# A change to a kernel

A Trainium2 kernel in raw Bass. Each change is traced through the code before it is run; then its result is given, and at the end why.

## The inputs

From the reference program:

~~~python
kernel_name = 'mk_gps_d1_gnn_r8_c8af1e'
~~~

The reference program's inputs, by name, type and shape:

~~~text
x: float32 [8192, 512]
src: int32 [131072]
dst: int32 [131072]
edge_weight: float32 [131072]
L0_gnn_weight: float32 [512, 512]
L0_mix_Wqkv: float32 [512, 1536]
L0_mix_bqkv: float32 [1536]
L0_mix_Pmat: float32 [64, 256]
L0_mix_Wproj: float32 [512, 512]
L0_mix_bproj: float32 [512]
L0_mix_W1: float32 [512, 1024]
L0_mix_b1: float32 [1024]
L0_mix_W2: float32 [1024, 512]
L0_mix_b2: float32 [512]
L0_mix_g1: float32 [512]
L0_mix_be1: float32 [512]
L0_mix_g2: float32 [512]
L0_mix_be2: float32 [512]
L0_ffn_W1: float32 [512, 512]
L0_ffn_b1: float32 [512]
L0_ffn_W2: float32 [512, 512]
L0_ffn_b2: float32 [512]
~~~

## The kernel

This version passes the check below. Parts that the changes do not touch are left out, as marked.

~~~python
import concourse.bass as bass
from concourse import mybir
from contextlib import ExitStack
F32 = mybir.dt.float32
F16 = mybir.dt.float16
I32 = mybir.dt.int32
ALU = mybir.AluOpType
ACT = mybir.ActivationFunctionType
X = mybir.AxisListType.X
P = 128
N, D, E = 8192, 512, 131072
KB = D // P
HEADS, DH, NF = 8, 64, 256
PAIRS = HEADS // 2
HID = 1024
JB = HID // P
EPS = 1e-5
KSUM_EPS = 1e-6
NT = 4
CT = NT * P
CHUNKS = N // CT
# ... lines 22 to 27 stand in the diff
BLOCKS = N // LANES
COLS = E // P
SORT_COLS = 4
CCOLS = COLS // CHUNKS
# ... lines 32 to 36 left out
YR = 4
GS = 4
AR = 8
TILES = E // P + BLOCKS
SUPERS = TILES // SUP
SEG = -(-SUPERS // (CHUNKS - B1))
# ... lines 43 to 46 left out
MMB = 4
# ... lines 48 to 54 left out
def order_of(uses):
    return {u: k for k, u in enumerate(uses)}
def some(name, n=4):
    return [(name, k) for k in range(n)]
# ... lines 59 to 99 stand in the diff
    h_d = nc.dram_tensor("h_d", (N, 2 * D), F16).ap()
    y_d = nc.dram_tensor("y_d", (N, D), F32).ap()
# ... lines 102 to 105 left out
    rows = lambda a: a.rearrange("(c t p) d -> p c t d", p=P, t=NT)
# ... lines 107 to 109 left out
    with ExitStack() as ctx:
        def sb(name, shape, dt=F32):
            return ctx.enter_context(nc.sbuf_tensor(name, shape, dt))
        def sem(name):
            return ctx.enter_context(nc.semaphore(name))
        def layer(area, size):
            at = [0]
            def lay(*shape, dt=F32):
                n = 1
                for s in shape:
                    n *= s
                words = n if dt != F16 else n // 2
                a = area[:, at[0]:at[0] + words]
                at[0] += words
                assert at[0] <= size, at[0]
                if dt != F32:
                    a = a.bitcast(dt)
                names = "abcde"[:len(shape)]
                if len(shape) > 1:
                    a = a.rearrange(f"p ({' '.join(names)}) -> p {' '.join(names)}", **dict(zip(names, shape)))
                return a
            return at, lay
        ident = sb("ident", [P, P])
        lane_ids = sb("lane_ids", [P, LANES])
# ... lines 134 to 138 left out
        pbd = sb("pbd", [P, 2, 2 * NF], F16)
        kv = sb("kv", [P, HEADS, 2, VW])
# ... lines 141 to 145 left out
        brow = sb("brow", [P, 2, D])
        bias_rows = sb("bias_rows", [34, D], F16)
        bv2, fb2r = bias_rows[0:2, :], bias_rows[32:34, :]
        minus = sb("minus", [34, P], F16)
        wproj_s = sb("wproj_s", [P, 2, KB, D], F16)
        w1_s = sb("w1_s", [P, 2, KB, HID], F16)
# ... lines 152 to 158 stand in the diff
        rec = edge[:, 0:3 * COLS].rearrange("p (c f) -> p c f", f=3)
        rec16 = edge[:, 0:3 * COLS].bitcast(F16).rearrange("p (c f) -> p c f", f=6)
        addr = edge[:, 3 * COLS:4 * COLS].bitcast(I32)
# ... lines 162 to 167 left out
        at, lay = layer(slots[:, :, :].rearrange("p t f -> p (t f)"), 3 * (TILES + 4))
# ... lines 169 to 172 left out
        at[0] = 0
        runs = lay(COLS); first_i = lay(COLS, dt=I32)
        ARENA = 29728
        arena = sb("arena", [P, ARENA])
        at, lay = layer(arena, ARENA)
# ... lines 178 to 186 left out
        first = lay(BLOCKS, CCOLS // 4, dt=F16)
        at[0] = WEIGHTS_END
# ... lines 189 to 198 left out
        lane_i = lay(LANES, dt=I32); blkid_i = lay(BLOCKS, SORT_COLS, dt=I32); blkid_f = lay(BLOCKS); row_f = lay(2)
        toti = lay(2, dt=I32); supn = lay(2); ends = lay(4)
# ... lines 201 to 210 stand in the diff
        at[0] = 0
        x2b = lay(YR, NT, D)
        at[0] += NT * D
# ... lines 214 to 221 left out
        f1_s = wproj_s
        f2_s = w1_s[:, :, :, :].rearrange("p h k n -> p (h k n)")[:, 0:2 * KB * D]\
# ... lines 224 to 232 stand in the diff
            tmp_made max_made exp_made kv_full kv_free rank_full rank_free addr_made scattered phase_done
# ... lines 234 to 240 stand in the diff
         x_loaded, xn_made, xn_stored, z_ready, z_made, first_loaded, q_stored, h_stored, mm_full, tr_full, hi_made, lo_made,
         tmp_made, max_made, exp_made, kv_full, kv_free, rank_full, rank_free, addr_made, scattered, phase_done,
# ... lines 243 to 249 stand in the diff
        out_stored = [sem(f"out_stored{s}") for s in range(YR)]
        agg_loaded = [sem(f"agg_loaded{s}") for s in range(2)]
# ... lines 252 to 256 left out
        def hold(eng, s, value):
            eng.wait_ge(s, value)
            eng.sem_inc(idle, 1)
        def b_val(i, key):
            return i * HL_B + (HL_B0 + HL_BT[key] + 1)
        def mm_a(i, key):
            return i * len(MM_A) + (MM_A[key] + 1)
        def mm_b(i, key):
            first = isinstance(i, int) and i == 0
            return MM_B0 + MM_B1[key] + 1 if first else i * len(MM_B) + (MM_BB + MM_B[key] + 1)
# ... lines 267 to 270 left out
        def bank_b(i, key):
            first = isinstance(i, int) and i == 0
            return mm_bank((MM_B1 if first else MM_B)[key])
# ... lines 274 to 283 left out
            def step(self, ins):
                ins.then_inc(dve_done, 1)
                self.n += 1
                return ins
            def value(self):
                if self.i is None:
                    return self.base + self.n
                return (self.i - self.first) * self.per + (self.base + self.n)
        block = ctx.enter_context(nc.Block())
        @block.sync
        def _(sp):
# ... lines 295 to 387 left out
            def flush(i, start, stop):
                if start == stop:
                    return
                with sp.Fori(start // AR, stop // AR) as r:
                    for a in range(AR):
                        s = (i - B1) * SEG + (r * AR + a)
                        hold(sp, acc_made, s + (ACC_CREDIT + 1))
                        up = sp.value_load(block_of[0:1, 0, bass.ds(s, 1)], min_val=0, max_val=2 * BLOCKS - 1)
                        down = sp.value_load(block_of[0:1, 1, bass.ds(s, 1)], min_val=0, max_val=2 * BLOCKS - 1)
                        for u, flagged in ((0, up), (1, down)):
                            with sp.If(flagged > BLOCKS - 1):
                                hold(sp, agg_stored[u], flagged * 16)
                                store_block(u, flagged, a)
                            with sp.If(flagged < BLOCKS):
# ... lines 402 to 408 stand in the diff
                load_q(i)
                flush(i, f2, f3)
# ... lines 411 to 416 left out
            def y_load(c):
                if c >= YR:
                    sp.wait_ge(out_stored[c % YR], 16 * (c // YR))
                sp.dma_start(x2b[:, c % YR, :, :], y_v[:, c, :, :]).then_inc(y_loaded[c % YR], 16)
# ... lines 421 to 424 left out
            def out_store(c):
                sp.wait_ge(out_made, NT * (c + 1))
                sp.dma_start(out_v[:, c, :, :], x2b[:, c % YR, :, :]).then_inc(out_stored[c % YR], 16)
            sp.wait_ge(qb_loaded, 16 * (CHUNKS + 1))
            sp.wait_ge(xnb_loaded, 16 * (CHUNKS + 1))
# ... lines 430 to 538 left out
        def _(act):
# ... lines 540 to 574 left out
            def a_chunk(i, par, last=False):
# ... lines 576 to 595 left out
                for h in range(PAIRS):
                    for t in range(NT):
                        m = NT * h + t
                        hold(act, max_made, i * MS + (m + 1))
                        for e in range(2):
                            ins = a.activation(kp[:, h % 2, t, e * NF:(e + 1) * NF],
                                               mm_bank(MM_A["e", m])[:, e * NF:(e + 1) * NF], ACT.Exp,
                                               bias=nmax[:, m, e:e + 1])
                        ins.then_inc(exp_made, 1)
                    if h == 0 and not first:
                        hold(act, h_stored, i * 16)
                    act.wait_ge(mm_full, mm_a(i, ("g", h)))
                    a.activation(hb[:, h, 0, :], mm_bank(MM_A["g", h]), ACT.Copy, scale=invs[:, par, h:h + 1])\
                        .then_inc(ga_hi, 1)
# ... lines 610 to 617 left out
            act.sem_inc(phase_done, 1)
            act.wait_ge(phase_done, 4)
# ... lines 620 to 647 stand in the diff
                        hold(act, lo_made, b_val(i, key))
                    elif not first:
                        hold(act, lo_made, b_val(i - 1, ("up", JB - MMB + u)))
# ... lines 651 to 657 stand in the diff
                    s = slot(KB + j)
                    act.wait_ge(mm_full, mm_b(i, ("up", j)))
                    both(s, gT[:, 0, j, :], bank_b(i, ("up", j)), ACT.Gelu, bias=b1c[:, j:j + 1], scale=1.0 / WS)
# ... lines 661 to 664 left out
            act.wait_ge(mm_full, MM_D0)
# ... lines 666 to 721 left out
        def _(dve):
            vec = nc.vector
            ch = Chain()
            def link(ins):
                ch.step(ins)
                hold(dve, dve_done, ch.value())
            def settle():
                hold(dve, dve_done, ch.value())
            norm_at = {}
            ROOT = 3 + 3 * 3
# ... lines 732 to 739 left out
            vec.tensor_copy(lane_ids[:, :], lane_i)
            vec.tensor_copy(block_ids[:, :, :], blkid_i)
            vec.tensor_copy(blkid_f, blkid_i[:, :, 0])
# ... lines 743 to 748 stand in the diff
            dve.wait_ge(zeroed, 16)
            link(vec.tensor_copy(bucket, srci))
# ... lines 751 to 765 left out
            vec.tensor_copy(be1_2[:, :, :], be1c[:, :].unsqueeze(2).broadcast_to([P, KB, 2])).then_inc(g1_made, 1)
            one_blocks(HIST_SPLIT, BLOCKS // OHB)
            def low(to, of, high, s, scale=WS):
                vec.scalar_tensor_tensor(to, of, scale, high, ALU.mult, ALU.subtract).then_inc(s, 1)
# ... lines 770 to 826 left out
            def root_part(p):
                if p:
                    hold(dve, dve_done, norm_at["root"])
                if p == 0:
                    ins = vec.tensor_scalar(vpe[:, :], mv[:, :, 1], EPS, None, ALU.add)
                elif p == 1:
                    ins = vec.tensor_scalar(guess[:, :], vpe[:, :].bitcast(I32), 1, None, ALU.logical_shift_right)
                elif p == 2:
                    ins = vec.tensor_scalar(rstd[:, :].bitcast(I32), guess[:, :], -1.0, float(0x5F3759DF),
                                            ALU.mult, ALU.add)
                elif p % 3 == 0:
                    ins = vec.scalar_tensor_tensor(half_vy[:, :], rstd[:, :], -0.5, rstd[:, :], ALU.mult, ALU.mult)
                elif p % 3 == 1:
                    ins = vec.tensor_tensor(half_vy[:, :], half_vy[:, :], vpe[:, :], ALU.mult)
                else:
                    ins = vec.scalar_tensor_tensor(rstd[:, :], half_vy[:, :], 1.5, rstd[:, :], ALU.add, ALU.mult)
                ch.step(ins)
                norm_at["root"] = ch.value()
# ... lines 845 to 904 left out
            def a_chunk(i, par, last=False):
# ... lines 906 to 912 left out
                def g_low(h):
                    hold(dve, ga_hi, i * NT + (h + 1))
                    vec.scalar_tensor_tensor(hb[:, h, 1, :], mm_bank(MM_A["g", h]), invs[:, par, h:h + 1],
                                             hb[:, h, 0, :], ALU.mult, ALU.subtract).then_inc(ga_lo, 1)
# ... lines 917 to 932 left out
                def maxima(h, t):
                    m = NT * h + t
                    hold(dve, mm_full, mm_a(i, ("e", m)))
                    vec.tensor_reduce(nmax[:, m, :], mm_bank(MM_A["e", m]).rearrange("p (e f) -> p e f", e=2),
# ... lines 937 to 947 stand in the diff
                            zt_low_a(i + 1, 1 - par, 2 * h - 4)
                            zt_low_a(i + 1, 1 - par, 2 * h - 3)
# ... lines 950 to 961 left out
                vec.scalar_tensor_tensor(addr[:, bass.ds(i * CCOLS, CCOLS)], posl, float(TILES), pos,
                                         ALU.mult, ALU.add).then_inc(addr_made, 1)
# ... lines 964 to 976 left out
            link(vec.tensor_scalar(kv[:, :, :, DH:VW], kv[:, :, :, DH:VW], KSUM_EPS, None, ALU.add))
# ... lines 978 to 983 stand in the diff
                    c = s * SUP + t
# ... lines 985 to 989 left out
            def seg_sum(i, k):
                s = (i - B1) * SEG + k
                hold(dve, seg_full, s + (SEG_CREDIT + 1))
                hold(dve, acc_saved, s + 1)
                hold(dve, acc_made, s + ACC_CREDIT)
                vec.scalar_tensor_tensor(acc[:, k % AR, :], acc[:, (k - 1) % AR, :], keep[:, bass.ds(s, 1)],
                                         ps[:, SEG0 + k % 2, :], ALU.mult, ALU.add).then_inc(acc_made, 1)
            def seg_oh(i, k):
                make_oh((i - B1) * SEG + (k + 2), k % 2)
# ... lines 999 to 1029 stand in the diff
                bank = mm_bank(t) if isinstance(i, int) and i == CHUNKS - 1 else mm_bank(MM_B["down", t])
                y = x1[:, t, :] if t < NT - 1 else y3
                vec.scalar_tensor_tensor(y, bank, 1.0 / WS, y, ALU.mult, ALU.add)\
                    .then_inc(y_made, 1)
# ... lines 1034 to 1041 left out
            def add_x(i, t):
# ... lines 1043 to 1045 left out
                vec.tensor_tensor(y, y, z2[:, t, :], ALU.add).then_inc(y0_made, 1)
            def b_chunk(i, count):
# ... lines 1048 to 1129 stand in the diff
                    for k in range(count_):
                        hold(dve, hi_made, b_val(i, (part, k)))
                        vec.tensor_tensor(to[:, 1, k, :], tmp_b[:, (u0 + k) % MMB, :], to[:, 0, k, :], ALU.subtract)\
# ... lines 1133 to 1140 stand in the diff
            dve.wait_ge(slots_loaded, 16)
            link(vec.memset(slots[:, TILES:TILES + 4, :], 0.0))
# ... lines 1143 to 1149 left out
            def take_x(c):
                dve.wait_ge(y_loaded[c % YR], 16 * (c // YR + 1))
                dve.wait_ge(agg_loaded[c % 2], 16 * (c // 2 + 1))
                for t in range(NT):
                    vec.scalar_tensor_tensor(x2b[:, c % YR, t, :], aggb[:, c % 2, t, :], 1.0, x2b[:, c % YR, t, :],
                                             ALU.mult, ALU.add, accum_out=total[:, t:t + 1]).then_inc(x2_made, 1)
# ... lines 1156 to 1219 left out
        def _(pe):
            mm, tr = nc.tensor.matmul, nc.tensor.transpose
            def mm3(bank, pairs, start=True):
                n = len(pairs) * len(PARTS)
                c = 0
                for lhs, rhs in pairs:
                    for p, q in PARTS:
                        ins = mm(bank, lhs[p], rhs[q], start=start and c == 0, stop=c == n - 1)
                        c += 1
                return ins
# ... lines 1230 to 1270 left out
            def transposes(bank, of, k):
                for t in range(NT):
                    last = tr(bank[:, t * P:(t + 1) * P], of[:, t, k * P:(k + 1) * P], ident[:, :])
                last.then_inc(tr_full, 1)
# ... lines 1275 to 1375 left out
            both = lambda w, *rest: [w[(slice(None), p) + rest] for p in range(2)]
            al = slice(None)
            def seg(i, k):
# ... lines 1379 to 1384 left out
                for c, (p, q) in enumerate(PARTS):
                    for u in range(SUP):
                        ins = mm(ps[u * LANES:(u + 1) * LANES, SEG0 + k % 2, :], oh[:, k % 2 * SUP + u, p, :],
# ... lines 1388 to 1493 stand in the diff
            b_chunk(CHUNKS - 1, SEG_LAST)
            pe.wait_ge(acc_made, SUPERS + ACC_CREDIT)
# ... lines 1496 to 1499 left out
            pe.wait_ge(lo_made, b_val(CHUNKS - 1, ("up", JB - 1)))
# ... lines 1501 to 1568 left out
~~~

## The check

Each version is built for the chip and then run in the instruction-level simulator with its race detector on. The run must end, and the outputs must be finite and agree with the reference within bounds. A version can fail by a data race, a semaphore race, a deadlock, NaN or inf, wrong values, a read of memory that it has not written, or a refusal by the build. The simulator fills memory that was never written with NaN and refuses most reads of bytes that still belong to an earlier tile.

## Change 1, to the kernel above

~~~diff
--- before.py
+++ after.py
@@ -22,6 +22,7 @@
 VW = DH + 1
 WS = 256.0
 FS = 2.0 ** 15
+MAX_SCALE = 64.0
 PARTS = ((0, 0), (0, 1), (1, 0))
 MS = NT * PAIRS
 LANES = 64
@@ -59,41 +60,37 @@
 MM_A = order_of(some("q") + some("k") + some("v")
                 + [u for h in range(PAIRS) for u in [("e", 4 * h + t) for t in range(NT)] + [("g", h)]])
 HL_B0 = 0
-B_STEPS = MS + 5
-DOWN_AT = (1, 2, 3, B_STEPS - 1)
+FU = MS
 def b_orders(first):
-    mm, tr = [], []
-    for n in range(B_STEPS):
-        if n < MS:
-            mm.append(("e", n))
-        if not first and n in DOWN_AT:
-            mm.append(("down", DOWN_AT.index(n)))
-        if 1 <= n <= MS:
-            tr.append(("q", n - 1))
-        if n >= 6 and (n - 6) % 4 == 0 and (n - 6) // 4 < NT:
-            tr.append(("att", (n - 6) // 4))
-        if n >= 7 and (n - 7) % 4 == 0 and (n - 7) // 4 < NT:
-            mm.append(("proj", (n - 7) // 4))
-    return order_of(mm + some("up", JB)), order_of(tr + some("h"))
-MM_B1, TR_B = b_orders(True)
-MM_B, _ = b_orders(False)
+    mm = []
+    for t in range(NT):
+        mm += [("e", PAIRS * t + h) for h in range(PAIRS)]
+        if not first and t < NT - 1:
+            mm.append(("down", t))
+    feature = lambda *units: [("f", 2 * u + e) for u in units for e in range(2)]
+    mm += feature(0, 1, 2, 3, 4) + [("a", 0)] + feature(5, 6) + [("a", 1)] + feature(7) + [("a", 2), ("a", 3)] + some("proj")
+    if not first:
+        mm.append(("down", NT - 1))
+    return order_of(mm + some("up", JB))
+MM_B1 = b_orders(True)
+MM_B = b_orders(False)
 HL_BT = order_of(some("att") + some("h") + some("up", JB))
 HL_B = len(HL_BT)
 MM_B0 = CHUNKS * len(MM_A)
 MM_BB = MM_B0 + len(MM_B1) - len(MM_B)
 MM_D0 = MM_BB + CHUNKS * len(MM_B)
-TR_B0 = 0
 for o in (MM_A, MM_B, MM_B1):
     assert not len(o) % MMB
+SEG_AT = ("d0 m0 d1 m1 d2 m2 m3 x f1 f3 n0 f4 f5 n1 f6 f7 n2 n3 p y h0 h1 h2 h3 u0 u1 u2 u3 u4 u5 u6 u7").split()
+SEG_FULL = (2, 1, 2, 1, 2, 1, 2, 1, 1, 1, 1, 1, 1, 1, 1, 1, 2, 2, 2, 2) + (1,) * (KB + JB)
+SEG_LESS = (0, 1, 0, 1, 0, 1, 1, 0, 1, 1, 1, 1, 1, 1, 1, 1, 2, 2, 0, 0) + (0,) * (KB + JB)
 def seg_plan(count):
-    plan = [2, 3, 3, 3, 2] + [1, 2, 1, 1] * 2 + [1] * 7 + [2] + [1] * KB + [0, 1] * (JB // 2)
-    if count < SEG:
-        plan = [0] * 6 + [1] * (B_STEPS - 7) + [2] + [0] * KB + [0] * JB
-        if count == 0:
-            plan = [0] * len(plan)
-    plan[6] += count - sum(plan)
-    assert sum(plan) == count and min(plan) >= 0
+    plan = dict(zip(SEG_AT, SEG_FULL if count == SEG else SEG_LESS if count else [0] * len(SEG_AT)))
+    assert sum(plan.values()) == count
     return plan
+def seg_before(count, place):
+    plan = seg_plan(count)
+    return sum(plan[p] for p in SEG_AT[:SEG_AT.index(place)])
 def build(nc, x, src, dst, ew, wgT, wqkv, bqkv, pmat, wproj, bproj, w1, b1, w2, b2, g1, be1, g2, be2,
           f1T, fb1, f2T, fb2, bqkv_c, out):
     xn_d = nc.dram_tensor("xn_d", (N, D), F32).ap()
@@ -152,7 +149,7 @@
         w2_s = sb("w2_s", [P, 2, JB, D], F16)
         stats = sb("stats", [P, NT, 6]); mv = sb("mv", [P, NT, 2]); rstd = sb("rstd", [P, NT]); shift = sb("shift", [P, NT])
         vpe = sb("vpe", [P, NT]); guess = sb("guess", [P, NT], I32); half_vy = sb("half_vy", [P, NT])
-        nmax = sb("nmax", [P, MS, 2]); rden = sb("rden", [P, MS, 2])
+        nmax = sb("nmax", [P, MS, 2]); rden = sb("rden", [P, PAIRS, 2 * NT]); row32 = sb("row32", [P, 1])
         total = sb("total", [P, NT]); nmean = sb("nmean", [P, 2, NT]); ssq = sb("ssq", [P, NT])
         rstd3 = sb("rstd3", [P, NT]); shift3 = sb("shift3", [P, NT])
         edge = sb("edge", [P, 4 * COLS])
@@ -201,10 +198,13 @@
         ones16 = lay(P, dt=F16); pick = lay(2 * P, dt=F16)
         at[0] = 0
         qTb = lay(2, 4, CT, dt=F16); xnb = lay(NT, D)
-        qp = lay(2, 2 * NF); qpT = lay(2, 4, P)
-        att = lay(2, D); attT = lay(2, 2, KB, P, dt=F16)
+        qpT0 = lay(4, CT); att = lay(2, NT * P); sel = lay(HEADS, P, dt=F16)
+        maxT = lay(CT, dt=F16); nm16 = lay(2, 4, 32, dt=F16); ident16 = lay(P, dt=F16); at[0] += P // 2
+        assert at[0] == YR * NT * D
         x1 = lay(NT, D); z2 = lay(NT, D)
         h2T = lay(2, KB, CT, dt=F16); gT = lay(2, JB, CT, dt=F16); tmp_b = lay(MMB, CT)
+        attT = h2T
+        qpT = (qpT0, tmp_b)
         oh = lay(2 * SUP, 2, LANES, dt=F16); lay(2 * SUP * LANES)
         acc = lay(AR, D); y3 = lay(D)
         ring = lay(GS, GT, 2 * D, dt=F16)
@@ -224,9 +224,9 @@
             .rearrange("p (h k n) -> p h k n", h=2, k=KB)
         ps = ctx.enter_context(nc.psum_tensor("ps", [P, 8, 512], F32))
         mm_bank = lambda u: ps[:, u % MMB, :]
-        TR0, KV_BANK, RANK_BANK, ATT_BANK, SEG0, COUNT_BANK = 4, 6, 7, 5, 6, 6
+        TR0, KV_BANK, RANK_BANK, ATT0, SEG0, COUNT_BANK = 4, 6, 7, 4, 6, 6
         F2_BANK, F1_BANK, Z3_BANK = 0, 4, 6
-        att_out = ps[:, ATT_BANK, 0:2 * VW].rearrange("p (h e) -> p h e", e=VW)
+        att_out = ps[:, ATT0:ATT0 + 2, 0:4 * VW].rearrange("p b (x e) -> p b x e", e=VW)
         names = """loaded_edges loaded_w loaded_w2 consts_made zeroed slots_cleared recs_loaded lanes_made recs_made scaled weights_high weights_low first_low
             counted onehot_made pe_setup dve_setup dve_done first_split first_stored setup_left
             x_loaded xn_made xn_stored z_ready z_made first_loaded q_stored h_stored mm_full tr_full hi_made lo_made
@@ -234,7 +234,7 @@
             slots_loaded idle qb_loaded xnb_loaded xb_made qpT_made att_full att_made x1_made z2_made y_made y_stored y3_stored
             brow_loaded oh_made seg_full acc_made acc_saved ffn_loaded tril_made ffn_high
             ffn_low xres_loaded y0_made x2_made mean_made sq_made norm_made z3_made zt_full zt_hi zt_lo f1_full g_tmp g_hi
-            g_lo f2_full out_made qk_hi qk_lo v_made ga_hi ga_lo za_full za_hi za_lo g1_made pe_bias""".split()
+            g_lo f2_full out_made qk_hi qk_lo v_made ga_hi ga_lo za_full za_hi za_lo g1_made pe_bias nm_made mt_full mt_made""".split()
         S = {n: sem(n) for n in names}
         (loaded_edges, loaded_w, loaded_w2, consts_made, zeroed, slots_cleared, recs_loaded, lanes_made, recs_made, scaled, weights_high, weights_low, first_low,
          counted, onehot_made, pe_setup, dve_setup, dve_done, first_split, first_stored, setup_left,
@@ -243,7 +243,7 @@
          slots_loaded, idle, qb_loaded, xnb_loaded, xb_made, qpT_made, att_full, att_made, x1_made, z2_made, y_made,
          y_stored, y3_stored, brow_loaded, oh_made, seg_full, acc_made, acc_saved, ffn_loaded, tril_made,
          ffn_high, ffn_low, xres_loaded, y0_made, x2_made, mean_made, sq_made, norm_made, z3_made, zt_full, zt_hi, zt_lo,
-         f1_full, g_tmp, g_hi, g_lo, f2_full, out_made, qk_hi, qk_lo, v_made, ga_hi, ga_lo, za_full, za_hi, za_lo, g1_made, pe_bias) = S.values()
+         f1_full, g_tmp, g_hi, g_lo, f2_full, out_made, qk_hi, qk_lo, v_made, ga_hi, ga_lo, za_full, za_hi, za_lo, g1_made, pe_bias, nm_made, mt_full, mt_made) = S.values()
         agg_stored = [sem(f"agg_stored{u}") for u in range(SUP)]
         gathered = [sem(f"gathered{s}") for s in range(GS)]
         y_loaded = [sem(f"y_loaded{s}") for s in range(YR)]
@@ -402,7 +402,7 @@
                                 hold(sp, agg_stored[u], flagged * 16 + AGG_CREDIT)
                         sp.sem_inc(acc_saved, 1)
             def b_chunk(i, count):
-                f1, f2, f3 = (sum(seg_plan(count)[0:n]) // AR * AR for n in (NT, MS, B_STEPS))
+                f1, f2, f3 = (seg_before(count, p) // AR * AR for p in ("m2", "f7", "p"))
                 flush(i, 0, f1)
                 store_y(i - 1)
                 flush(i, f1, f2)
@@ -620,28 +620,29 @@
             def both(t_slot, high, of, func, **kw):
                 a.activation(t_slot, of, func, **kw).then_inc(tmp_made, 1)
                 a.activation(high, of, func, **kw).then_inc(hi_made, 1)
+            def feature_exp(i, u):
+                h, fe = divmod(u, 4)
+                if h >= 2 and not fe:
+                    hold(act, att_full, i * PAIRS + (h - 1))
+                act.wait_ge(mm_full, mm_b(i, ("f", u)))
+                a.activation(qpT[h % 2][:, fe, :], bank_b(i, ("f", u)), ACT.Exp).then_inc(exp_made, 1)
+            def att_high(i, h):
+                act.wait_ge(mm_full, mm_b(i, ("a", h)))
+                a.activation(attT[:, 0, h, :], bank_b(i, ("a", h)), ACT.Copy).then_inc(hi_made, 1)
             def b_chunk(i):
                 first = isinstance(i, int) and i == 0
-                for n in range(B_STEPS):
-                    if n < MS:
-                        act.wait_ge(max_made, i * MS + (CHUNKS * MS + n + 1))
-                        for e in range(2):
-                            ins = a.activation(qp[:, n % 2, e * NF:(e + 1) * NF],
-                                               bank_b(i, ("e", n))[:, e * NF:(e + 1) * NF], ACT.Exp,
-                                               bias=nmax[:, n, e:e + 1])
-                        ins.then_inc(exp_made, 1)
-                    if 1 <= n <= MS:
-                        m = n - 1
-                        if m >= 2:
-                            hold(act, att_full, i * MS + (m - 1))
-                        act.wait_ge(tr_full, i * len(TR_B) + (TR_B0 + TR_B["q", m] + 1))
-                        a.activation(qpT[:, m % 2, :, :], ps[:, TR0, :], ACT.Copy).then_inc(qpT_made, 1)
-                    if ("att", (n - 6) // 4) in TR_B and (n - 6) % 4 == 0:
-                        t = (n - 6) // 4
-                        if t >= 2:
-                            hold(act, mm_full, mm_b(i, ("proj", t - 2)))
-                        act.wait_ge(tr_full, i * len(TR_B) + (TR_B0 + TR_B["att", t] + 1))
-                        a.activation(attT[:, t % 2, 0, :, :], ps[:, TR0, :], ACT.Copy).then_inc(hi_made, 1)
+                for t in range(NT):
+                    act.wait_ge(mt_full, i * NT + (t + 1))
+                    a.activation(maxT[:, t * P:(t + 1) * P], ps[:, TR0 + t % 2, t * P:(t + 1) * P], ACT.Copy)\
+                        .then_inc(mt_made, 1)
+                if not first:
+                    hold(act, lo_made, b_val(i - 1, ("up", JB - 1)))
+                for u in range(FU):
+                    feature_exp(i, u)
+                    if u in (9, 13):
+                        att_high(i, (u - 9) // 4)
+                att_high(i, 2)
+                att_high(i, 3)
                 def slot(u):
                     if u >= MMB:
                         key = ("h", u - MMB) if u < 2 * MMB else ("up", u - 2 * MMB)
@@ -651,7 +652,7 @@
                     return tmp_b[:, u % MMB, :]
                 for k in range(KB):
                     s = slot(k)
-                    act.wait_ge(tr_full, i * len(TR_B) + (TR_B0 + TR_B["h", k] + 1))
+                    act.wait_ge(tr_full, i * KB + (k + 1))
                     both(s, h2T[:, 0, k, :], ps[:, TR0 + k % 2, :], ACT.Identity, bias=be2c[:, k:k + 1], scale=g2c[:, k:k + 1])
                 act.dma_start(z2, x_v[:, i, :, :]).then_inc(xres_loaded, 16)
                 for j in range(JB):
@@ -743,6 +744,7 @@
             vec.tensor_copy(tile_f, tile_i)
             link(vec.tensor_scalar(toti[:, 1:2], toti[:, 0:1], 31, None, ALU.bitwise_and))
             vec.tensor_copy(row_f[:, 0:1], toti[:, 1:2])
+            vec.tensor_copy(row32[:, :], toti[:, 1:2])
             dve.wait_ge(loaded_edges, 16)
             link(vec.tensor_scalar(lanei, srci, LANES - 1, None, ALU.bitwise_and))
             link(vec.tensor_scalar(srci, srci, 6, None, ALU.logical_shift_right))
@@ -937,11 +939,10 @@
                                       X, ALU.max, negate=True).then_inc(max_made, 1)
                 for h in range(PAIRS):
                     if h:
+                        g_low(h - 1)
                         rank(i, RANK_E[h - 1][1])
                     maxima(h, 0)
                     maxima(h, 1)
-                    if h:
-                        g_low(h - 1)
                     if h >= 2:
                         kv_add(i, h - 2)
                         if not last:
@@ -978,6 +979,10 @@
             dve.sem_inc(phase_done, 1)
             dve.wait_ge(phase_done, 4)
             link(vec.memset(acc[:, AR - 1, :], 0.0))
+            vec.memset(nm16[:, :, :, :], 0.0)
+            vec.tensor_copy(ident16, ident[:, :])
+            link(vec.tensor_scalar(sel[:, :, :], lane_ids[:, 0:HEADS].unsqueeze(2).broadcast_to([P, HEADS, P]),
+                                   row32[:, 0:1], MAX_SCALE, ALU.is_equal, ALU.mult))
             dve.wait_ge(brow_loaded, 32)
             def make_oh(s, b):
                 for t in range(SUP):
@@ -999,31 +1004,27 @@
             def seg(i, k):
                 seg_sum(i, k)
                 seg_oh(i, k)
-            def norm_part(i, t, p):
-                y, c = rstd[:, t:t + 1], slice(t, t + 1)
-                if p:
-                    hold(dve, dve_done, norm_at[t])
-                if p == 0:
-                    ins = vec.bn_stats(stats[:, t, :], x1[:, t, :])
-                elif p == 1:
-                    ins = vec.bn_aggr(mv[:, t, :], stats[:, t, :])
-                elif p == 2:
-                    ins = vec.tensor_scalar(vpe[:, c], mv[:, c, 1], EPS, None, ALU.add)
-                elif p == 3:
-                    vec.tensor_scalar(half_vy[:, c], vpe[:, c], -0.5, None, ALU.mult)
-                    ins = vec.tensor_scalar(guess[:, c], vpe[:, c].bitcast(I32), 1, None, ALU.logical_shift_right)
-                elif p == 4:
-                    ins = vec.tensor_scalar(y.bitcast(I32), guess[:, c], -1.0, float(0x5F3759DF), ALU.mult, ALU.add)
-                elif p == 11:
-                    vec.tensor_scalar(z2[:, t, :], x1[:, t, :], mv[:, t, 0:1], y, ALU.subtract, ALU.mult)\
+            def norm_rows(i):
+                hold(dve, z2_made, i * NT) if not (isinstance(i, int) and i == 0) else None
+                def rows_stats(t):
+                    hold(dve, x1_made, i * NT + (t + 1))
+                    return vec.bn_stats(stats[:, t, :], x1[:, t, :])
+                for t in range(NT):
+                    dve.wait_ge(mm_full, mm_b(i, ("proj", t)))
+                    vec.scalar_tensor_tensor(x1[:, t, :], bank_b(i, ("proj", t)), 1.0 / WS, xnb[:, t, :],
+                                             ALU.mult, ALU.add).then_inc(x1_made, 1)
+                    if t:
+                        rows_stats(t - 1)
+                link(rows_stats(NT - 1))
+                for t in range(NT):
+                    last = vec.bn_aggr(mv[:, t, :], stats[:, t, :])
+                link(last)
+                for p in range(ROOT):
+                    root_part(p)
+                settle()
+                for t in range(NT):
+                    vec.tensor_scalar(z2[:, t, :], x1[:, t, :], mv[:, t, 0:1], rstd[:, t:t + 1], ALU.subtract, ALU.mult)\
                         .then_inc(z2_made, 1)
-                    return
-                elif p % 2:
-                    ins = vec.scalar_tensor_tensor(vpe[:, c], y, y, half_vy[:, c], ALU.mult, ALU.mult)
-                else:
-                    ins = vec.scalar_tensor_tensor(y, vpe[:, c], 1.5, y, ALU.add, ALU.mult)
-                ch.step(ins)
-                norm_at[t] = ch.value()
             def take_down(i, t):
                 dve.wait_ge(mm_full, mm_down(i, t))
                 dve.wait_ge(y0_made, i * NT + (t + 1))
@@ -1048,82 +1049,68 @@
                 first = isinstance(i, int) and i == 0
                 todo = seg_plan(count)
                 done = [0]
-                def fill(n):
-                    for _ in range(n):
+                def fill(place):
+                    for _ in range(todo[place]):
                         seg(i, done[0])
                         done[0] += 1
-                for n in range(B_STEPS):
-                    t_norm, at_norm = divmod(n - 8, 4)
-                    def part(k):
-                        if 0 <= t_norm < NT - 1:
-                            norm_part(i, t_norm, 3 * at_norm + k)
-                    if at_norm:
-                        part(0)
-                    if 3 <= n < MS + 3:
-                        m = n - 3
-                        t, h = m // PAIRS, m % PAIRS
-                        hold(dve, att_full, i * MS + (m + 1))
-                        ch.step(vec.reciprocal(rden[:, m, :], att_out[:, :, DH]))
-                        made = ch.value()
-                        if at_norm:
-                            part(1)
-                        hold(dve, dve_done, made)
-                        vec.tensor_tensor(att[:, t % 2, h * P:(h + 1) * P].rearrange("p (h e) -> p h e", e=DH),
-                                          att_out[:, :, 0:DH], rden[:, m, :].unsqueeze(2).broadcast_to([P, 2, DH]),
-                                          ALU.mult).then_inc(att_made, 1)
-                    elif at_norm:
-                        part(1)
-                    if n < MS:
-                        dve.wait_ge(mm_full, mm_b(i, ("e", n)))
-                        vec.tensor_reduce(nmax[:, n, :], bank_b(i, ("e", n)).rearrange("p (e f) -> p e f", e=2),
+                for t in range(NT):
+                    for h in range(PAIRS):
+                        m = PAIRS * t + h
+                        dve.wait_ge(mm_full, mm_b(i, ("e", m)))
+                        vec.tensor_reduce(nmax[:, m, :], bank_b(i, ("e", m)).rearrange("p (e f) -> p e f", e=2),
                                           X, ALU.max, negate=True).then_inc(max_made, 1)
-                    if not first and 2 <= n <= NT:
-                        take_down(i - 1, n - 2)
-                    if n == 1:
-                        hold(dve, xnb_loaded, i * 16 + 16)
-                        vec.tensor_tensor(xnb, xnb, brow[:, 0, :].unsqueeze(1).broadcast_to([P, NT, D]), ALU.add)\
-                            .then_inc(xb_made, 1)
-                    if n >= 8 and n % 4 == 0:
-                        t = n // 4 - 2
-                        u = ("proj", t)
-                        if t == 0:
-                            hold(dve, xb_made, i + 1)
-                            if not first:
-                                hold(dve, y_stored, i * 16)
-                        dve.wait_ge(mm_full, mm_b(i, u))
-                        vec.scalar_tensor_tensor(x1[:, t, :], bank_b(i, u), 1.0 / WS, xnb[:, t, :],
-                                                 ALU.mult, ALU.add).then_inc(x1_made, 1)
-                        hold(dve, x1_made, i * NT + (t + 1))
-                        if t < NT - 1:
-                            part(0)
-                            fill(min(1, todo[n]))
-                            part(1)
-                            fill(max(0, todo[n] - 1))
-                        else:
-                            for p in range(5):
-                                norm_part(i, t, p)
-                            for k in range(2):
-                                if count:
-                                    seg_sum(i, done[0])
-                                norm_part(i, t, 5 + 2 * k)
-                                if count:
-                                    seg_oh(i, done[0])
-                                    done[0] += 1
-                                norm_part(i, t, 6 + 2 * k)
-                            assert todo[n] == (2 if count else 0)
-                            for p in range(9, 12):
-                                norm_part(i, t, p)
-                            if not first:
-                                take_down(i - 1, NT - 1)
-                    else:
-                        fill(todo[n])
-                    part(2)
-                    if n >= 6 and (n - 6) % 4 == 0 and (n - 6) // 4 < NT:
-                        t = (n - 6) // 4
-                        hold(dve, hi_made, b_val(i, ("att", t)))
-                        vec.tensor_tensor(attT[:, t % 2, 1, :, :].rearrange("p k n -> p (k n)"), ps[:, TR0, :],
-                                          attT[:, t % 2, 0, :, :].rearrange("p k n -> p (k n)"), ALU.subtract)\
-                            .then_inc(lo_made, 1)
+                    if t >= 2:
+                        hold(dve, mt_full, i * NT + (t - 1))
+                    hold(dve, max_made, i * MS + (CHUNKS * MS + PAIRS * (t + 1)))
+                    vec.tensor_scalar(nm16[:, t % 2, :, 0:HEADS],
+                                      nmax[:, PAIRS * t:PAIRS * (t + 1), :].rearrange("p h e -> p (h e)").unsqueeze(1)
+                                      .broadcast_to([P, 4, HEADS]), 1.0 / MAX_SCALE, None, ALU.mult).then_inc(nm_made, 1)
+                    if t < NT - 1:
+                        fill(f"d{t}")
+                        if not first:
+                            take_down(i - 1, t)
+                    fill(f"m{t}")
+                fill("x")
+                hold(dve, xnb_loaded, i * 16 + 16)
+                vec.tensor_tensor(xnb, xnb, brow[:, 0, :].unsqueeze(1).broadcast_to([P, NT, D]), ALU.add)\
+                    .then_inc(xb_made, 1)
+                def divide(h):
+                    hold(dve, att_full, i * PAIRS + (h + 1))
+                    r = rden[:, h, :].rearrange("p (b x) -> p b x", b=2)
+                    link(vec.reciprocal(r, att_out[:, :, :, DH]))
+                    vec.tensor_tensor(att[:, h % 2, :].rearrange("p (b x e) -> p b x e", b=2, e=DH),
+                                      att_out[:, :, :, 0:DH], r.unsqueeze(3).broadcast_to([P, 2, NT, DH]),
+                                      ALU.mult).then_inc(att_made, 1)
+                def att_low(h):
+                    hold(dve, hi_made, b_val(i, ("att", h)))
+                    vec.tensor_tensor(attT[:, 1, h, :], bank_b(i, ("a", h)), attT[:, 0, h, :], ALU.subtract)\
+                        .then_inc(lo_made, 1)
+                fill("f1")
+                fill("f3")
+                divide(0)
+                fill("n0")
+                fill("f4")
+                att_low(0)
+                fill("f5")
+                divide(1)
+                fill("n1")
+                fill("f6")
+                att_low(1)
+                fill("f7")
+                divide(2)
+                fill("n2")
+                att_low(2)
+                divide(3)
+                fill("n3")
+                att_low(3)
+                fill("p")
+                hold(dve, xb_made, i + 1)
+                if not first:
+                    hold(dve, y_stored, i * 16)
+                norm_rows(i)
+                if not first:
+                    take_down(i - 1, NT - 1)
+                fill("y")
                 for part, to, count_, u0 in (("h", h2T, KB, 0), ("up", gT, JB, KB)):
                     if part == "up":
                         add_b2(i)
@@ -1133,8 +1120,8 @@
                             .then_inc(lo_made, 1)
                         if part == "up" and k % 2:
                             add_x(i, k // 2)
-                        fill(todo[B_STEPS + u0 + k])
-            B_LINKS = MS + 11 * NT + 2
+                        fill(part[0] + str(k))
+            B_LINKS = PAIRS + 2 + ROOT + 2
             ch.enter(0, B_LINKS)
             b_chunk(0, 0)
             ch.leave(1)
@@ -1388,106 +1375,149 @@
                                  ring[:, gr % GS, k % GSUP * SUP + u, q * D:(q + 1) * D],
                                  start=c == 0, stop=c == len(PARTS) - 1)
                 ins.then_inc(seg_full, 1)
-            def down(i, t, bank):
-                mm3(bank, [(both(gT, j, slice(t * P, (t + 1) * P)), both(w2_s, j, al)) for j in range(JB)])\
-                    .then_inc(mm_full, 1)
+            def down(i, t, bank, between=None):
+                for half in range(2):
+                    for j in range(half * JB // 2, (half + 1) * JB // 2):
+                        for c, (p, q) in enumerate(PARTS):
+                            ins = mm(bank, gT[:, p, j, t * P:(t + 1) * P], w2_s[:, q, j, :], start=j == 0 and c == 0,
+                                     stop=j == JB - 1 and c == len(PARTS) - 1)
+                    if between and not half:
+                        between()
+                ins.then_inc(mm_full, 1)
             def b_chunk(i, count):
                 first = isinstance(i, int) and i == 0
                 table = MM_B1 if first else MM_B
                 todo = seg_plan(count)
                 done = [0]
-                def fill(n):
-                    for _ in range(n):
+                def fill(place):
+                    for _ in range(todo[place]):
                         seg(i, done[0])
                         done[0] += 1
-                def take(key):
-                    u = table[key]
-                    if u < MMB:
+                def before(u):
+                    if u < 0:
+                        return "hi", b_val(i - 1, ("up", JB + u))
+                    name, k = list(table)[u]
+                    if name == "e":
+                        return "max", i * MS + (CHUNKS * MS + k + 1)
+                    if name == "f":
+                        return "exp", i * MS + (CHUNKS * MS + k + 1)
+                    if name == "a":
+                        return "lo", b_val(i, ("att", k))
+                    if name == "down":
+                        return "y", i * NT + (k + 1 - NT)
+                    if name == "proj":
+                        return "x1", i * NT + (k + 1)
+                    return "hi", b_val(i, ("up", k))
+                frees = {"hi": hi_made, "max": max_made, "exp": exp_made, "lo": lo_made, "y": y_made, "x1": x1_made}
+                def take(*keys):
+                    us = [table[key] for key in keys]
+                    waits = dict(before(u - MMB) for u in us if u >= MMB or not first)
+                    for name, value in waits.items():
+                        pe.wait_ge(frees[name], value)
+                    return [mm_bank(u) for u in us]
+                def feature(u):
+                    h, f = divmod(u, 2)
+                    banks = take(("f", 2 * u), ("f", 2 * u + 1))
+                    for c, (p, q) in enumerate(PARTS):
+                        for e in range(2):
+                            rows = slice(e * DH, (e + 1) * DH)
+                            mm(banks[e], pbd[rows, p, e * NF + f * P:e * NF + (f + 1) * P], qTb[rows, q, h, :],
+                               start=c == 0, stop=False)
+                    pe.wait_ge(mt_made, i * NT + NT)
+                    for e in range(2):
+                        rows = slice(e * 2 * 32, e * 2 * 32 + 32)
+                        mm(banks[e], sel[rows, 2 * h + e, :], maxT[rows, :], start=False, stop=True).then_inc(mm_full, 1)
+                def att_product(h):
+                    pe.wait_ge(exp_made, i * MS + (CHUNKS * MS + 4 * h + 4))
+                    if h:
+                        pe.wait_ge(att_made, i * PAIRS + h)
+                    for t in range(NT):
+                        for e in range(2):
+                            for f in range(2):
+                                ins = mm(att_out[:, t // 2, t % 2 * 2 + e, :], qpT[h % 2][:, 2 * f + e, t * P:(t + 1) * P],
+                                         kv[:, 2 * h + e, f, :], start=f == 0, stop=f == 1)
+                    ins.then_inc(att_full, 1)
+                def att_turn(h):
+                    bank, = take(("a", h))
+                    pe.wait_ge(att_made, i * PAIRS + (h + 1))
+                    for t in range(NT):
+                        ins = tr(bank[:, t * P:(t + 1) * P], att[:, h % 2, t * P:(t + 1) * P], ident[:, :])
+                    ins.then_inc(mm_full, 1)
+                pe.wait_ge(qb_loaded, i * 16 + 16)
+                for t in range(NT):
+                    for h in range(PAIRS):
+                        bank, = take(("e", PAIRS * t + h))
+                        mm(bank, qTb[:, 0, h, t * P:(t + 1) * P], pbd[:, 0, :], start=True, stop=True).then_inc(mm_full, 1)
+                    if t < NT - 1:
                         if not first:
-                            pe.wait_ge(hi_made, b_val(i - 1, ("up", JB - MMB + u)))
-                        return mm_bank(u)
-                    name, k = list(table)[u - MMB]
-                    if name == "e":
-                        pe.wait_ge(exp_made, i * MS + (CHUNKS * MS + k + 1))
-                    elif name == "down":
-                        pe.wait_ge(y_made, i * NT + (k + 1 - NT))
-                    elif name == "proj":
-                        pe.wait_ge(x1_made, i * NT + (k + 1))
-                    else:
-                        pe.wait_ge(hi_made, b_val(i, ("up", k)))
-                    return mm_bank(u)
-                def take_tr(key):
-                    name, k = key
-                    if name == "h" and k >= 2:
-                        pe.wait_ge(hi_made, b_val(i, ("h", k - 2)))
-                    if name == "h":
-                        if k == 0:
-                            pe.wait_ge(lo_made, b_val(i, ("att", NT - 1)))
-                        return ps[:, TR0 + k % 2, :]
-                    if TR_B[key] == 0:
-                        if not first:
-                            pe.wait_ge(hi_made, b_val(i - 1, ("h", 2)))
-                    else:
-                        name, k = list(TR_B)[TR_B[key] - 1]
-                        if name == "q":
-                            pe.wait_ge(qpT_made, i * MS + (k + 1))
+                            if t == 0:
+                                pe.wait_ge(lo_made, b_val(i - 1, ("up", JB - 1)))
+                            down(i - 1, t, take(("down", t))[0], lambda: fill(f"d{t}"))
                         else:
+                            fill(f"d{t}")
+                    fill(f"m{t}")
+                    pe.wait_ge(nm_made, i * NT + (t + 1))
+                    if t >= 2:
+                        pe.wait_ge(mt_made, i * NT + (t - 1))
+                    mm(ps[:, TR0 + t % 2, t * P:(t + 1) * P], nm16[:, t % 2, :, :].rearrange("p g r -> p (g r)"), ident16,
+                       start=True, stop=True).then_inc(mt_full, 1)
+                fill("x")
+                feature(0)
+                feature(1)
+                fill("f1")
+                feature(2)
+                feature(3)
+                fill("f3")
+                att_product(0)
+                fill("n0")
+                feature(4)
+                fill("f4")
+                att_turn(0)
+                feature(5)
+                fill("f5")
+                att_product(1)
+                fill("n1")
+                feature(6)
+                fill("f6")
+                att_turn(1)
+                feature(7)
+                fill("f7")
+                att_product(2)
+                fill("n2")
+                att_turn(2)
+                att_product(3)
+                fill("n3")
+                att_turn(3)
+                banks = []
+                for t in range(NT):
+                    banks += take(("proj", t))
+                    for k in range(KB - 1):
+                        if t == 0:
                             pe.wait_ge(lo_made, b_val(i, ("att", k)))
-                    return ps[:, TR0, :]
-                pe.wait_ge(qb_loaded, i * 16 + 16)
-                for n in range(B_STEPS):
-                    if n < MS:
-                        t, h = n // PAIRS, n % PAIRS
-                        bank = take(("e", n))
-                        mm3(bank, [(both(qTb, h, slice(t * P, (t + 1) * P)), both(pbd, al))]).then_inc(mm_full, 1)
-                    if not first and n in DOWN_AT[:-1]:
-                        if n == DOWN_AT[0]:
-                            pe.wait_ge(lo_made, b_val(i - 1, ("up", JB - 1)))
-                        down(i - 1, DOWN_AT.index(n), take(("down", DOWN_AT.index(n))))
-                    fill(min(1, todo[n]))
-                    if 1 <= n <= MS:
-                        m = n - 1
-                        pe.wait_ge(exp_made, i * MS + (CHUNKS * MS + m + 1))
-                        bank = take_tr(("q", m))
-                        for r in range(4):
-                            ins = tr(bank[:, r * P:(r + 1) * P], qp[:, m % 2, r * P:(r + 1) * P], ident[:, :])
-                        ins.then_inc(tr_full, 1)
-                    fill(max(0, todo[n] - 1))
-                    if not first and n == DOWN_AT[-1]:
-                        down(i - 1, NT - 1, take(("down", NT - 1)))
-                    if 2 <= n < MS + 2:
-                        m = n - 2
-                        pe.wait_ge(qpT_made, i * MS + (m + 1))
-                        if m >= 1:
-                            pe.wait_ge(att_made, i * MS + m)
-                        h = m % PAIRS
-                        for e in range(2):
-                            for c in range(2):
-                                ins = mm(att_out[:, e, :], qpT[:, m % 2, e * 2 + c, :], kv[:, 2 * h + e, c, :],
-                                         start=(c == 0), stop=(c == 1))
-                        ins.then_inc(att_full, 1)
-                    if n >= 6 and (n - 6) % 4 == 0 and (n - 6) // 4 < NT:
-                        t = (n - 6) // 4
-                        pe.wait_ge(att_made, i * MS + (t * PAIRS + PAIRS))
-                        bank = take_tr(("att", t))
-                        for k in range(KB):
-                            ins = tr(bank[:, k * P:(k + 1) * P], att[:, t % 2, k * P:(k + 1) * P], ident[:, :])
-                        ins.then_inc(tr_full, 1)
-                    if n >= 7 and (n - 7) % 4 == 0 and (n - 7) // 4 < NT:
-                        t = (n - 7) // 4
-                        pe.wait_ge(lo_made, b_val(i, ("att", t)))
-                        mm3(take(("proj", t)),
-                            [([attT[:, t % 2, p, k, :] for p in range(2)], both(wproj_s, k, al)) for k in range(KB)])\
-                            .then_inc(mm_full, 1)
+                        for c, (p, q) in enumerate(PARTS):
+                            mm(banks[t], attT[:, p, k, t * P:(t + 1) * P], wproj_s[:, q, k, :],
+                               start=k == 0 and c == 0, stop=False)
+                fill("p")
+                pe.wait_ge(lo_made, b_val(i, ("att", KB - 1)))
+                for t in range(NT):
+                    for c, (p, q) in enumerate(PARTS):
+                        ins = mm(banks[t], attT[:, p, KB - 1, t * P:(t + 1) * P], wproj_s[:, q, KB - 1, :],
+                                 start=False, stop=c == len(PARTS) - 1)
+                    ins.then_inc(mm_full, 1)
+                if not first:
+                    down(i - 1, NT - 1, take(("down", NT - 1))[0])
+                fill("y")
                 pe.wait_ge(z2_made, i * NT + NT)
                 for k in range(KB):
-                    transposes(take_tr(("h", k)), z2, k)
-                    fill(todo[B_STEPS + k])
+                    if k >= 2:
+                        pe.wait_ge(hi_made, b_val(i, ("h", k - 2)))
+                    transposes(ps[:, TR0 + k % 2, :], z2, k)
+                    fill(f"h{k}")
                 pe.wait_ge(lo_made, b_val(i, ("h", KB - 1)))
                 for j in range(JB):
-                    mm3(take(("up", j)), [(both(w1_s, k, slice(j * P, (j + 1) * P)), both(h2T, k, al))
-                                          for k in range(KB)]).then_inc(mm_full, 1)
-                    fill(todo[B_STEPS + KB + j])
+                    mm3(take(("up", j))[0], [(both(w1_s, k, slice(j * P, (j + 1) * P)), both(h2T, k, al))
+                                             for k in range(KB)]).then_inc(mm_full, 1)
+                    fill(f"u{j}")
             b_chunk(0, 0)
             with pe.Fori(B1, CHUNKS - 1) as i:
                 b_chunk(i, SEG)
~~~

### Trace

1. Hunks in order.
- Constants: `MAX_SCALE`.
- `b_orders` gets new keys `f` and `a`, `TR_B` goes, and the segment plan becomes a dict by place.
- `rden` is reshaped and `row32` added.
- Arena: `qpT0`, `att`, `sel`, `maxT`, `nm16`, `ident16`; `attT = h2T`; `qpT = (qpT0, tmp_b)`.
- `att_out` spans banks 4 and 5. New semaphores: `nm_made`, `mt_full`, `mt_made`.
- SP: flush points. ACT: `b_chunk`. DVE: `row32`, moved `g_low`, constants, `norm_rows`, `b_chunk`, `B_LINKS`. PE: `down`, `b_chunk`.

2. Table against PE order, middle chunk: e0-3=0..3, down0=4, e4-7=5..8, down1=9, e8-11=10..13, down2=14, e12-15=15..18, f0-9=19..28, a0=29, f10-13=30..33, a1=34, f14-15=35,36, a2=37, a3=38, proj=39..42, down3=43, up=44..51. That is 52 entries, divisible by 4. PE issues feature 0-4, turn 0, feature 5-6, turn 1, feature 7, turn 2, turn 3, proj, down 3, up: the same order, with one `mm_full` each. The first chunk has 48, also divisible by 4, so chunk 1 starts on bank 0.

3. Does `before(u - MMB)` name the last reader of each bank?
- e: only the DVE reduce, `max_made`. f: only the ACT exp, `exp_made` at (CHUNKS+i)*16+k+1. a: ACT, then DVE, closed by `lo_made`.
- down: `y_made` i*4+k-3, which is (i-1)*4+k+1. proj: `x1_made`. up: ACT's second read, `hi_made`.
- `take` with two keys keeps the larger value of a shared name, since the dict's later entry wins and values rise.

4. Could those waits form a cycle?
- e7 (8) waits for down0's y; DVE runs e0-3, nm16, `d0`, `take_down`, and PE issues the `d0` segments inside `down`. No cycle.
- feature(6) at 32,33 waits for f9 and a0's low part; DVE's `att_low(0)` comes after `f4`, and ACT's `att_high(0)` after u=9.
- ACT's exp u=8 waits for `att_full` i*4+1, product 0, issued before feature 4. u=12 waits for product 1, issued before feature 6.
- a3 (38) waits for a1 low. proj3 (42) waits for a3 low, after turn 3. down3 (43) waits for `x1_made` of proj0, whose stop has been issued. up3 (47) waits for `y_made` i*4, from `take_down(i-1, 3)` after `norm_rows`.

5. Segment plan. SEG_FULL sums to 8 before m2, 12 through x, 19 before f7, 24 before p, 28 through y and 40 with the h and u places. SEG_LESS sums to 16. The old plans' printed lists also sum to 40 and 16. SP's cuts are 8, 16, 24 and 0, 8, 16. Before `y_stored`, DVE reaches 26 segments. `store_y` sits behind only 8, and `take_down(i-1, 2)` precedes m2. The eight `acc` slots bridge from 16 to 19 before `f7`. Both sides consume the places in the same order.

6. Maximum path. `nmax[:, 4t+h, e]` flattens to head 2h+e. `nm16[:, t % 2, :, 0:HEADS]` is [P,4,8] and the rest is zeroed by memset. The product with `ident16` gives row g*32+r, so maxT rows 0-31 and 64-95 each hold the heads. `sel` is 64 where row mod 32 equals the head, and 64 × (-max/64) = -max. The fp16 rounding and the high-only maximum scale all features of one head and token alike, and numerator and denominator share that factor. No value is unwritten: `maxT` takes all 128 rows. The line filling `toti[:, 0:1]` is left out; the name and the mask 31 suggest the partition index.

7. Matmul legality. K=64 at rows 0 and 64, and K=32 at rows 0 and 64, have matching operand starts, all fp16, N=512. Could row tiles collide? The two e values write different banks, `banks[e]`. Within one bank of one `feature` both tile heights begin at the same row group. The Trainium skill's PSUM page flags different row tiles in one bank × quadrant; here, within one `feature`, the 32-row tile begins at the same row as the 64-row one, so the warned case of different row tiles is absent between these matmuls.

8. Banks 4 and 5. mt t=2 waits for `mt_made` i*4+1, t=3 for i*4+2. Product 0 follows `mt_made` i*4+4, each later product waits for `att_made`, and the h transposes follow `z2_made`. Within `att_out` each 65-column group finishes before the next `start`, so cleared bits harm no open group (PSUM page). 4*65=260 columns fit.

9. Aliases. `tmp_b` as `qpT[1]`: the first exp waits for `lo_made` of the last up of i-1. Head 3 reuses it after product 1. The h stage writes it after `tr_full` i*4+1, which PE signals after product 3. `attT` over `h2T`: the previous up reads precede turn 0 on PE; the h stage writes after proj. `att[:, 0]` rewritten by divide(2) follows `att_full` of product 2, issued after turn 0. `nm16` rewritten at t=2 waits for `mt_full` i*4+1. `maxT` of the next chunk follows `mt_full`, after the earlier feature matmuls in PE order (TensorE page: matmuls complete in program order).

10. Arena: 2048+2048+2048+1024+512+256+128+64+64 = 8192, meeting the assert. `rden` keeps 32 words; `row32` adds one.

11. DVE chain: 4 divides, 2 statistics links, ROOT=12, plus the existing 2 matches `B_LINKS`. Reciprocal is followed by `link`. `norm_rows` holds `x1_made` before each bn_stats, and `settle` guards rstd. `r.unsqueeze(3)` is [P,2,4,64], matching column t*128+e*64 in `att`. Each op takes one PSUM input.

12. Does the next q load outrun the reads of `qTb`, which now last until feature 7 instead of e15? `load_q` has an unchanged body, left out. If its wait were on e15 it would race; if on the sixteenth `exp_made` it would now cover feature 7. The moved cut at "f7" suits the later read, but orders only segment 15, after f4. This stays open on an unseen line. The same holds for phase-A stores against the early memset of `nm16`, and for the phase C loads.

13. `g_low(h - 1)` moved ahead of `rank` and two maxima: `MM_A` puts g(h-1) before e of h, and its exps depend only on maxima already taken. The PE rank order is left out; nothing printed closes a cycle.

14. Weighing: every printed count, bank and alias agrees. The riskiest access is the feature matmuls' late read of `qTb`, whose closing wait is inside unseen `load_q`. Of the printed ones it is `tmp_b` reused as `qpT[1]`, closed by `hold(act, lo_made, b_val(i - 1, ("up", JB - 1)))` and the `tr_full` wait. The forecast is a pass, with a data race on `qTb` as the main alternative.

Verdict before the run: it passes the check (chance of passing: 69 in 100).

### Result

The version passed the check. It also gave the right result on a Trainium2 chip.

## Why change 1 passed

A near version failed with a data race:

~~~text
PsumBankConflict: PSUM bank conflict (core 0): PE WRITE(ps) and the earlier Activation READ(ps) both use PSUM bank 4, partitions 0-31, and nothing orders them: the earlier instruction is Activation instruction #1037 and engine PE is only synchronized with Activation instructions through #1036.
Prior Instruction I-13146 : ACT Activation wait:S[mt_full]>=1 out=[dt.float16@arena_set+15360:[[59456, 128], [1, 128]]] in=[dt.float32@ps_set+2048:[[4096, 128], [1, 128]], 0, 1, 0] func=ActivationFunctionType.Copy  update:S[mt_made]++1
[cut]
~~~

From that version to this one:

~~~diff
--- before.py
+++ after.py
@@ -634,5 +634,5 @@
                 for t in range(NT):
                     act.wait_ge(mt_full, i * NT + (t + 1))
-                    a.activation(maxT[:, t * P:(t + 1) * P], ps[:, TR0, t * P:(t + 1) * P], ACT.Copy)\
+                    a.activation(maxT[:, t * P:(t + 1) * P], ps[:, TR0 + t % 2, t * P:(t + 1) * P], ACT.Copy)\
                         .then_inc(mt_made, 1)
                 if not first:
@@ -1458,5 +1458,7 @@
                     fill(f"m{t}")
                     pe.wait_ge(nm_made, i * NT + (t + 1))
-                    mm(ps[:, TR0, t * P:(t + 1) * P], nm16[:, t % 2, :, :].rearrange("p g r -> p (g r)"), ident16,
+                    if t >= 2:
+                        pe.wait_ge(mt_made, i * NT + (t - 1))
+                    mm(ps[:, TR0 + t % 2, t * P:(t + 1) * P], nm16[:, t % 2, :, :].rearrange("p g r -> p (g r)"), ident16,
                        start=True, stop=True).then_inc(mt_full, 1)
                 fill("x")
~~~

The easiest break is in banks 4 and 5 while the row maxima are turned. PE writes `ps[:, TR0 + t % 2, t * P:(t + 1) * P]`, and ACT copies the same slice into `maxT`. Nothing DVE does for `nm_made` waits for that copy. In the near version every t used bank 4, `TR0`, and PE waited only for `nm_made`. The message names the ACT read with `wait:S[mt_full]>=1`, which is the copy for t=0 of chunk 0. The PE write is not identified; it is likely the turn for t=1. Its columns are disjoint from the read, which does not help: the message objects to bank 4, partitions 0-31, and the PSUM page says the same of bank × quadrant.

Here t=0 and t=1 use banks 4 and 5. Turn 2 returns to bank 4 after `pe.wait_ge(mt_made, i * NT + (t - 1))` with value i*4+1, so copy 0 is done. Turn 3 waits for i*4+2, copy 1. `pe.wait_ge(mt_made, i * NT + NT)` in `feature` then orders all four copies before `att_product(0)` takes both banks. The bank-and-quadrant rule comes from the message and the skill page; the ordering comes from the code. The version also gave the right result on the chip.

The trace in hindsight. Step 8 decided it, with the waits i*4+1, i*4+2 and i*4+4, which recount correctly. It never put the question for turn 1 against copy 0, closed only by `TR0 + t % 2`. Recounted: 52 and 48 table entries, 40 and 16 segments, 8192 arena words, 12 root links. Step 12 rested on the left-out `load_q` and step 13 on the unseen rank order; step 6 guessed what fills `toti[:, 0:1]`. The pass shows no fault there, though the lines that order the `qTb` reload remain unseen.

To carry over. When a change makes PE write successive slices of one PSUM bank and quadrant while another engine copies out earlier slices, check that each write either goes to another bank or quadrant or waits for the copy; disjoint columns do not separate them.
